# A change to a kernel

A Trainium2 kernel in raw Bass. Each change is traced through the code before it is run; then its result is given, and at the end why.

## The inputs

The reference program's inputs, by name, type and shape:

~~~text
x: float32 [2, 512, 1024]
ctx_4096: float32 [2, 1024, 1024]
L0_attn_Wq: float32 [1024, 1024]
L0_attn_Wk: float32 [1024, 256]
L0_attn_Wv: float32 [1024, 256]
L0_attn_Wo: float32 [1024, 1024]
L0_xattn_x1_scale: float32 [1]
L0_xattn_x1_zp: float32 [1]
L0_xattn_x2_scale: float32 [1]
L0_xattn_x2_zp: float32 [1]
L0_ffn_weight: float32 [1024, 1024]
L0_ffn_bias: float32 [1024]
~~~

## The kernel

This version passes the check below. Parts that the changes do not touch are left out, as marked.

~~~python
from contextlib import ExitStack
import numpy as np
import concourse.bass as bass
import concourse.mybir as mybir
F32 = mybir.dt.float32
F16 = mybir.dt.float16
I16 = mybir.dt.int16
U8 = mybir.dt.uint8
ALU = mybir.AluOpType
ACT = mybir.ActivationFunctionType
AX = mybir.AxisListType
P = 128
B, T, D = 2, 512, 1024
S2 = 1024
HEADS, KV, DH = 32, 8, 32
HG = HEADS // KV
HALF = DH // 2
KT = D // P
TT = T // P
NT = B * TT
# ... lines 21 to 26 stand in the diff
QK_SCALE = 2.0 ** 2
V_SCALE = 2.0 ** 4
P_LOG_SCALE = 12 * float(np.log(2.0))
M_UNIT = 2.0 ** 7
# ... lines 31 to 35 left out
SEG = [0, 512, 1024, 896]
SCORES = 1280
QK_ROWS = 3 * DH
ST_ROWS = QK_ROWS + 2
def build(nc, x, ctx_in, wq, wk, wv, wo, s1, z1, s2, z2, ffn_wt, ffn_b, rope_t, ident_t, half_t, out):
    x_tiles = x.rearrange("b (t p) d -> p (b t) d", p=P)
    out_tiles = out.rearrange("b (t p) d -> p (b t) d", p=P)
    ctx_tiles = ctx_in.rearrange("b (k p) n -> p (b k) n", p=P)
# ... lines 44 to 48 left out
    with ExitStack() as es:
# ... lines 50 to 61 left out
        qstack = sb("qstack", [P, HEADS, T], F16)
        kreg = sb("kreg", [P, NG * T // 2], F32)
        kstack = kreg[:, :].bitcast(F16).rearrange("p (g t) -> p g t", g=NG)
# ... lines 65 to 68 left out
        ident_h, ident_m, mask_s, mask_st = (halves[:, i, :] for i in range(4))
# ... lines 70 to 74 left out
        mt = sb("mt", [P, HG, TT], F32)
        mh = sb("mh", [P, 2, HG * TT], F16)
        mrow = sb("mrow", [2 * HG * TT, P], F16)
# ... lines 78 to 88 left out
        rt1, rt2 = s1reg[:, 5120:5632], s1reg[:, 5632:6144]
        rx = s1reg[:, 6656:7168]
        xhl = s1reg[:, 6144:6656].bitcast(F16).rearrange("p (s n) -> p s n", s=2)
        xres = s1reg[:, 7168:8192].rearrange("p (s n) -> p s n", s=2)
# ... lines 93 to 101 left out
        ctx_st = s1reg[:, 5120:7168].rearrange("p (s n) -> p s n", s=2)
# ... lines 103 to 106 left out
        qtile = wkvf[:, 1280:1792]
        ffn_out = [tmp[:, 0, :], tmp[:, 1, :], stage[:, 2, :], stage[:, 3, :]]
        fw_tiles = wkvf[:, 0:2048].rearrange("p (s n) -> p s n", s=2)
        junk = wkvf[:, 2048:2560].bitcast(F16)
# ... lines 111 to 116 left out
        cbz = kreg[:, 0:2048].rearrange("p (b n) -> p b n", b=B)
        bqm = kreg[:, 2048:3072]
        q1 = kreg[:, 3072:4096].bitcast(F16).rearrange("p (s n) -> p s n", s=2)
        q2 = qstack[:, :, :].rearrange("p h t -> p (h t)").rearrange("p (k n) -> p k n", n=D)
# ... lines 121 to 129 stand in the diff
        xin_in = [sem(f"xin_in{i}") for i in range(4)]
        w_in = [sem(f"w_in{i}") for i in range(2)]
        dve_step = sem("dve_step")
        pool_step = sem("pool_step")
# ... lines 134 to 139 left out
        proj_done, rope_mul = sem("proj_done"), sem("rope_mul")
        rope_x, rope_hi, rope_lo = sem("rope_x"), sem("rope_hi"), sem("rope_lo")
        q_out = sem("q_out")
        scr_written, stack_ready = sem("scr_written"), sem("stack_ready")
        s_done, s_max = sem("s_done"), sem("s_max")
        m_hi, m_ready, mt_done = sem("m_hi"), sem("m_ready"), sem("mt_done")
        mrow_ready, mrow_in = sem("mrow_ready"), sem("mrow_in")
        st_done, e_done, ph_done = sem("st_done"), sem("e_done"), sem("ph_done")
        pl_done = [sem(f"pl_done{j}") for j in range(HG)]
        den_done, pv_done = sem("den_done"), sem("pv_done")
        den_rows, den_inv, den_cols = sem("den_rows"), sem("den_inv"), sem("den_cols")
        o_norm = sem("o_norm")
        ot_hi, ot_lo = sem("ot_hi"), sem("ot_lo")
        xres_in = [sem(f"xres_in{i}") for i in range(2)]
        wo_done, wo_added = sem("wo_done"), sem("wo_added")
        ctx_in = [sem(f"ctx_in{i}") for i in range(2)]
        stage_in = [sem(f"stage_in{i}") for i in range(8)]
        ctx_byte, ctx_done = sem("ctx_byte"), sem("ctx_done")
# ... lines 158 to 165 left out
        par_ready, xn_ready, bias_in = sem("par_ready"), sem("xn_ready"), sem("bias_in")
        acc_done, acc_floor, out_biased = sem("acc_done"), sem("acc_floor"), sem("out_biased")
        out_dve = sem("out_dve")
        out_written = [sem(f"out_written{i}") for i in range(4)]
# ... lines 170 to 181 stand in the diff
            for n in range(2):
                eng.dma_start(wst[:, c % 2, n, :, :],
                              w_src[c][:, P * n:P * n + P].rearrange("(k p) c -> p k c", p=P)).then_inc(w_in[c % 2], 16)
        def weight_parts(c, hl):
# ... lines 186 to 188 left out
                return [(reg[:, hl, tile:tile + 2, :, :].rearrange("p n k c -> p (n k c)"),
                         src.rearrange("p n k c -> p (n k c)"))]
            return [(reg[:, hl, tile + n, :, 64 * f:64 * f + 64].rearrange("p k (h i) -> p k h i", h=HG),
                     src[:, n, :, :].rearrange("p k (h f i) -> p k h f i", h=HG, f=2)[:, :, :, f, :])
# ... lines 193 to 199 stand in the diff
            return base + (0 if t < TT else 1 if t < 6 else 2)
        def p_free(eng, head):
            if head >= SLOTS:
                eng.wait_ge(pv_done, (head - SLOTS) // HG + 1)
        def two_banks(at):
            return ps[:, at:at + 2, :]
# ... lines 206 to 218 left out
        def ft_bits(t):
            return ps[:, ft_bank(t), :].bitcast(I16).rearrange("p (k n) -> p k n", k=KT)
        def half(h):
            return slice(512 * h, 512 * h + 512)
# ... lines 223 to 225 left out
        def _(sp):
            for t in range(TT):
                sp.dma_start(xin[:, t, :], x_tiles[:, t, :]).then_inc(xin_in[t], 16)
            for c in range(2):
                load_weight(sp, c)
            sp.dma_start(rope[:, :, :], rope_t.rearrange("s p t -> p s t")).then_inc(const_in, 16)
            sp.dma_start(halves[:, :, :], half_t.rearrange("s p t -> p s t")).then_inc(const_in, 16)
            for i, v in enumerate((s1, s2, z1, z2)):
                sp.dma_start(qs[:, i:i + 1], v.rearrange("(a n) -> a n", a=1).broadcast_to([P, 1])).then_inc(par_in, 16)
# ... lines 235 to 286 stand in the diff
                sp.wait_ge(wo_added, c - 1)
                sp.dma_start(xres[:, c % 2, :], x_tiles[:, c // 2, 512 * (c % 2):512 * (c % 2) + 512]).then_inc(xres_in[c % 2], 16)
            def output_tile(t):
                sp.wait_ge(out_dve, t + 1)
                sp.dma_start(out_tiles[:, t, :], ffn_out[t % 4]).then_inc(out_written[t % 4], 16)
            sp.wait_ge(pv_done, NG)
            for i in range(4):
                ffn_tile(i)
            sp.dma_start(bqm, ffn_b.rearrange("(a n) -> a n", a=1).broadcast_to([P, D])).then_inc(bias_in, 16)
            residual(9)
            sp.wait_ge(ot_lo, NG)
            for i in range(4, 7):
                ffn_tile(i)
            sp.wait_ge(ctx_byte, 2 * KT)
# ... lines 301 to 305 left out
            for h in range(2):
                sp.wait_ge(out_dve, NT + h)
                sp.dma_start(out_tiles[:, NT - 1, half(h)], ffn_out[3][:, half(h)]).then_inc(out_written[3], 16)
            for i in range(4):
                sp.wait_ge(out_written[i], 48 if i == 3 else 32)
        @block.scalar
        def _(act):
# ... lines 313 to 317 left out
            def xt_high(t):
                for h in range(2):
                    act.wait_ge(xt_done, 2 * t + h + 1)
                    dst = xT[:, 0, KT * (t // TT) + 4 * h:KT * (t // TT) + 4 * h + 4, P * (t % TT):P * (t % TT) + P]
                    nc.scalar.activation(dst, ps[:, 2 * (t % 2) + h, :].rearrange("p (k n) -> p k n", k=4),
                                         ACT.Copy).then_inc(xt_hi, 1)
            def weight_high(c):
                act.wait_ge(w_in[c % 2], 32 * (c // 2 + 1))
                for dst, src in weight_parts(c, 0):
                    nc.scalar.activation(dst, src, ACT.Copy, scale=W_SCALE).then_inc(w_hi, 1)
# ... lines 328 to 340 left out
            def rope_high(n):
                act.wait_ge(rope_x, n + 1)
                if n:
                    act.wait_ge(scr_written, n * 32)
                nc.scalar.activation(xhl[:, 0, :], rx, ACT.Copy).then_inc(rope_hi, 1)
# ... lines 346 to 366 left out
            rope_high(1)
# ... lines 368 to 370 left out
            for n in range(2, 4):
                weight_high(n)
                next_weight(n)
                if n == 2:
                    rope_high(n)
                for t in range(2 * n, 2 * n + 2):
                    v_high(t)
            rope_high(3)
# ... lines 379 to 381 left out
            for n in range(4, 10):
                if n + 2 < NCH:
                    weight_high(n + 2)
                rope_high(n)
                next_weight(n + 2)
            def max_row(G, first=False):
# ... lines 388 to 394 stand in the diff
                    act.wait_ge(pl_done[(j + 2) % HG], G + (j >= 2))
                nc.scalar.activation(ebuf[:, j % 2, :], st_ps[:, 0:SCORES], ACT.Exp, scale=EXP_SCALE,
                                     bias=P_LOG_SCALE).then_inc(e_done, 1)
            def p_high(G, j):
                act.wait_ge(e_done, G * 4 + (j + 1))
                p_free(act, HG * G + j)
                nc.scalar.activation(ph(HG * G + j), ebuf[:, j % 2, :], ACT.Copy).then_inc(ph_done, 1)
            def ot_high(G):
                act.wait_ge(o_norm, G + 1)
                nc.scalar.activation(xT[:, 0, G, :], osum, ACT.Copy).then_inc(ot_hi, 1)
            rope_high(10)
            max_row(0, True)
            rope_high(11)
            act.wait_ge(w_lo, W_AT[NCH])
            def ctx(i, e, visit):
                act.wait_ge(ctx_in[e], visit)
                if not (isinstance(visit, int) and visit == 16):
                    act.wait_ge(ctx_done, i - 1)
                nc.scalar.activation(bytes8[:, e, :], ctx_st[:, e, :], ACT.Identity, scale=qs[:, 5:6],
                                     bias=qs[:, 3:4]).then_inc(ctx_byte, 1)
            def q_copy(G):
                act.wait_ge(proj_done, G + 13)
# ... lines 417 to 445 stand in the diff
                if t < 2:
                    act.wait_ge(ctx_done, 15 + t)
                else:
# ... lines 449 to 451 left out
            def ln_xq(t):
# ... lines 453 to 455 left out
                elif t >= 2:
# ... lines 457 to 459 left out
            def q1_total(t):
# ... lines 461 to 463 left out
                nc.scalar.activation(junk, q1[:, t % 2, :], ACT.Copy, accum_out=ra[:, 0, t:t + 1]).then_inc(q1_sum, 1)
            def q1t_copy(t):
                act.wait_ge(q1t_done, t + 1)
                b, tt = t // TT, t % TT
                nc.scalar.activation(xT[:, 0, KT * b:KT * b + KT, P * tt:P * tt + P],
                                     ps[:, 0, :].bitcast(F16).rearrange("p (k n) -> p k n", k=KT),
                                     ACT.Copy).then_inc(q1t_out, 1)
            def weight_int_high(k):
                if k == 0:
                    act.wait_ge(wo_done, 2 * NT)
# ... lines 474 to 477 left out
                nc.scalar.activation(ffT[:, 0, k, :], fw_bits(k), ACT.Copy).then_inc(fw_hi, 1)
            def ft_high(t):
                act.wait_ge(ft_done, t + 1)
                nc.scalar.activation(ft_dst(t, 0), ft_bits(t), ACT.Copy).then_inc(ft_hi, 1)
# ... lines 482 to 554 left out
        def _(dve):
# ... lines 556 to 560 left out
            def scalars():
# ... lines 562 to 571 left out
                nc.vector.tensor_tensor(qs[:, 17:18], qs[:, 8:9], qs[:, 14:15], ALU.mult).then_inc(par_ready, 1)
# ... lines 573 to 576 left out
            def rstd(i, scale):
                c = ln_cols(i)
                nc.vector.tensor_scalar(rt[:, 0, c], mv[:, c, 1], EPS, None, ALU.add).then_inc(var_ready, 1)
# ... lines 580 to 585 left out
                last = nc.vector.scalar_tensor_tensor(rt[:, 5, c], mv[:, c, 0], -1.0, rt[:, 4, c], ALU.mult, ALU.mult)
                if LN2 <= i < LN3:
                    link(last)
                    link(nc.vector.tensor_scalar(rt[:, 4, c], rt[:, 4, c], qs[:, 4:5], None, ALU.mult))
                    last = nc.vector.tensor_scalar(rt[:, 5, c], rt[:, 5, c], qs[:, 4:5], qs[:, 2:3], ALU.mult, ALU.add)
                last.then_inc(norm_ready, 1)
            def xt_low(t):
                for h in range(2):
                    dve.wait_ge(xt_hi, 2 * t + h + 1)
                    at = (slice(KT * (t // TT) + 4 * h, KT * (t // TT) + 4 * h + 4), slice(P * (t % TT), P * (t % TT) + P))
                    nc.vector.tensor_tensor(xT[:, 1, at[0], at[1]],
                                            ps[:, 2 * (t % 2) + h, :].rearrange("p (k n) -> p k n", k=4),
                                            xT[:, 0, at[0], at[1]], ALU.subtract).then_inc(xt_lo, 1)
            def weight_low(c):
                for n, ((dst, src), (high, _)) in enumerate(zip(weight_parts(c, 1), weight_parts(c, 0))):
                    dve.wait_ge(w_hi, W_AT[c] + n + 1)
                    nc.vector.scalar_tensor_tensor(dst, src, W_SCALE, high, ALU.mult, ALU.subtract).then_inc(w_lo, 1)
            def v_low(t):
                dve.wait_ge(v_hi, t + 1)
                nc.vector.scalar_tensor_tensor(vext[:, t % TT, KV * (t // TT):KV * (t // TT) + KV, DH:2 * DH],
                                               ps[:, 4 + t % 2, 0:256].rearrange("p (k d) -> p k d", k=KV),
                                               V_SCALE / (X_SCALE * W_SCALE), vext[:, t % TT, KV * (t // TT):KV * (t // TT) + KV, 0:DH],
                                               ALU.mult, ALU.subtract).then_inc(v_lo, 1)
            def rotate(n, tile, ready=None):
                dve.wait_ge(*(ready or (proj_done, n + 1)))
                if not (isinstance(n, int) and n == 0):
                    dve.wait_ge(rope_x, n)
# ... lines 613 to 627 stand in the diff
                nc.vector.tensor_scalar(mh[:, 0, :], m, 1.0 / M_UNIT, None, ALU.mult).then_inc(m_hi, 1)
                dve.wait_ge(m_hi, G + 1)
                nc.vector.scalar_tensor_tensor(mh[:, 1, :], m, 1.0 / M_UNIT, mh[:, 0, :], ALU.mult,
                                               ALU.subtract).then_inc(m_ready, 1)
            def p_low(G, j):
                dve.wait_ge(ph_done, G * 4 + (j + 1))
                nc.vector.tensor_tensor(pl(HG * G + j), ebuf[:, j % 2, :], ph(HG * G + j), ALU.subtract).then_inc(pl_done[j], 1)
            def heads_norm(G):
                dve.wait_ge(den_done, G + 1)
                flat_sum = dsum[:, :, :].rearrange("p c r -> p (c r)")
                nc.vector.transpose(flat_sum, ps[:, DEN, :]).then_inc(den_rows, 1)
                dve.wait_ge(den_rows, G + 1)
                nc.vector.reciprocal(dcol[:, :], dsum[:, :, 0]).then_inc(den_inv, 1)
                dve.wait_ge(den_inv, G + 1)
                nc.vector.transpose(flat_sum, dcol[:, :].unsqueeze(2).broadcast_to([P, T // DH, DH])).then_inc(den_cols, 1)
                dve.wait_ge(pv_done, G + 1)
                dve.wait_ge(den_cols, G + 1)
                if G:
                    dve.wait_ge(ot_lo, G)
                nc.vector.tensor_tensor(osum, ps[:, NUM, :], flat_sum, ALU.mult).then_inc(o_norm, 1)
            def wo_add(c, slot, bank, visit):
                dve.wait_ge(wo_done, c + 1)
                dve.wait_ge(xres_in[slot], visit)
                nc.vector.scalar_tensor_tensor(x1[:, :, :].rearrange("p t (h n) -> p (t h) n", h=2)[:, one(c), :],
                                               ps[:, bank:bank + 1, :], 1.0 / (V_SCALE * W_SCALE),
                                               xres[:, slot:slot + 1, :], ALU.mult, ALU.add).then_inc(wo_added, 1)
# ... lines 654 to 681 left out
                    v_low(t)
            weight_low(4)
            weight_low(5)
# ... lines 685 to 732 stand in the diff
                dve.wait_ge(ln_affine, t + 1)
                if t >= 2:
                    dve.wait_ge(q1t_done, t - 1)
# ... lines 736 to 742 left out
            def context_add(t):
                dve.wait_ge(xa_done, t + 1)
                dve.wait_ge(xa_prepared, t + 1)
                nc.vector.scalar_tensor_tensor(x1[:, t, :], flat(ctx_acc(t)), qs[:, 14:15], x1[:, t, :],
                                               ALU.mult, ALU.add).then_inc(xa_added, 1)
            def needs_low(b):
                dve.wait_ge(gram_done, b + 1)
                nc.vector.reduce_max(peak[:, b:b + 1], ps[:, FLAG, 0:P * (b + 1)], AX.X).then_inc(peak_done, 1)
                dve.wait_ge(peak_done, b + 1)
                nc.vector.tensor_scalar(ind[:, b:b + 1], peak[:, b:b + 1], 0.0, None, ALU.is_gt).then_inc(ind_ready, 1)
            def set_flag(b):
                dve.wait_ge(ind_sum, b + 1)
                nc.vector.tensor_copy(flag[:, b:b + 1], ps[:, FLAG, 256 + b:257 + b]).then_inc(flag_ready, 1)
# ... lines 756 to 770 left out
            def layer_out(t):
                dve.wait_ge(acc_floor, t + 1)
                nc.vector.tensor_tensor(out16[:, t % 2, :], acc16[:, t % 2, :], bq16, ALU.add).then_inc(out_biased, 1)
# ... lines 774 to 776 left out
                nc.vector.scalar_tensor_tensor(ffn_out[t % 4], out16[:, t % 2, :], 1.0 / FRAC, x1[:, t, :],
                                               ALU.mult, ALU.add).then_inc(out_dve, 1)
# ... lines 779 to 865 left out
        def _(pool):
            nc.gpsimd.memset(kstack[QK_ROWS:ST_ROWS, :, :], -M_UNIT).then_inc(setup, 1)
            pool.wait_ge(setup, 1)
            def rotated_b(n):
                if n:
                    pool.wait_ge(rope_lo, n)
                pool.wait_ge(rope_mul, n + 1)
                nc.gpsimd.tensor_tensor(rx, rt1, rt2, ALU.add).then_inc(rope_x, 1)
                pool.wait_ge(rope_hi, n + 1)
# ... lines 875 to 887 stand in the diff
                nc.gpsimd.tensor_tensor(pl(HG * G + j), ebuf[:, j % 2, :], ph(HG * G + j), ALU.subtract).then_inc(pl_done[j], 1)
# ... lines 889 to 905 stand in the diff
                steps[0] += 1
                ins.then_inc(pool_step, 1)
                pool.wait_ge(pool_step, steps[0])
            def corrections(t):
# ... lines 910 to 912 left out
                link(nc.gpsimd.tensor_scalar(x1[:, t, :], x1[:, t, :], 1.0, ra[:, 1, t:t + 1], ALU.mult, ALU.add))
                pool.wait_ge(cb_out, t // TT + 1)
                nc.gpsimd.tensor_tensor(x1[:, t, :], x1[:, t, :], cbz[:, t // TT, :], ALU.subtract).then_inc(xa_prepared, 1)
            def weight_int(k):
                pool.wait_ge(stage_in[k], 16)
                if k == 0:
                    pool.wait_ge(pv_done, NG)
                nc.gpsimd.tensor_scalar(fw_bits(k), fw_slot(k), FRAC, 0.0, ALU.mult, ALU.add).then_inc(fw_pool, 1)
# ... lines 921 to 925 left out
        def _(pe):
            mm = nc.tensor.matmul
            def xt(t):
                pe.wait_ge(xn_ready, t + 1)
                for h in range(2):
                    if t >= 2:
                        pe.wait_ge(xt_lo, 2 * (t - 2) + h + 1)
                    for k in range(4):
                        last = nc.tensor.transpose(ps[:, 2 * (t % 2) + h, P * k:P * k + P],
                                                   xin[:, t % TT, P * (4 * h + k):P * (4 * h + k) + P], ident[:, :])
                    last.then_inc(xt_done, 1)
            PAIRS = ((0, 0), (0, 1), (1, 0))
            def project(out_ap, w, b, ks=range(KT)):
                for k in ks:
                    for n, (ws, xs) in enumerate(PAIRS):
                        last = mm(out_ap, w(ws, k), xT[:, xs, KT * b + k, :], start=(k == 0 and n == 0),
                                  stop=(k == KT - 1 and n == 2))
                return last
            def first_k_tile():
                pe.wait_ge(w_hi, W_AT[1])
                pe.wait_ge(xt_hi, NT)
                for n, (ws, xs) in enumerate(PAIRS):
# ... lines 948 to 950 left out
                    for k in range(KT):
                        last = mm(ps[:, FILL, :], wkv[:, ws, 0, k, :], xT[:, xs, k, :], start=(k == 0 and n == 0),
                                  stop=(k == KT - 1 and n == 2))
                last.then_inc(proj_done, 1)
            def k_tile(n):
                if n >= 2:
                    pe.wait_ge(rope_mul, n - 1)
                project(ps[:, FILL - n % 2, :], lambda s, k: wkv[:, s, n % 2, k, :], n // 2).then_inc(proj_done, 1)
            def v_tile(t):
                pe.wait_ge(w_lo, W_AT[2])
                if t >= 2:
                    pe.wait_ge(v_lo, t - 1)
                for k in range(KT):
                    for n, (xs, ws) in enumerate(PAIRS):
# ... lines 965 to 987 stand in the diff
                if not (isinstance(G, int) and G == 0 and j == 0):
                    pe.wait_ge(e_done, G * 4 + j)
                for k in range(TT):
                    n = T - P * k
                    mm(st_ps[:, SEG[k]:SEG[k] + n], kstack[0:ST_ROWS, one(G), P * k:P * k + P],
                       qstack[0:ST_ROWS, one(slot + j), P * k:T], start=True, stop=False)
                    last = mm(st_ps[:, SEG[k]:SEG[k] + P], ident_m, mask_st, start=False, stop=True)
                last.then_inc(st_done, 1)
            def values(G):
                for j in range(HG):
                    pe.wait_ge(pl_done[j], G + 1)
# ... lines 999 to 1004 stand in the diff
                        for j in range(HG):
                            last = mm(ps[DH * j:DH * j + DH, bank, P * k:T], weight(k), part(HG * G + j)[:, SEG[k]:SEG[k] + n],
                                      start=(first and k == 0), stop=(final and k == TT - 1))
                    return last
                product(DEN, ph, lambda k: ones_h[:, 0:DH], True, False)
                product(DEN, pl, lambda k: ones_h[:, 0:DH], False, True).then_inc(den_done, 1)
                product(NUM, ph, lambda k: vext[:, k, G, 0:DH], True, False)
                product(NUM, ph, lambda k: vext[:, k, G, DH:2 * DH], False, False)
                product(NUM, pl, lambda k: vext[:, k, G, 0:DH], False, True).then_inc(pv_done, 1)
# ... lines 1014 to 1029 left out
            for n in range(4, 12):
                pe.wait_ge(w_lo, W_AT[2 + (n - 4) // 2 + 1])
                pe.wait_ge(rope_mul, n - 1)
                for half in range(2):
                    last = project(ps[:, FILL - n % 2, :], lambda s, k: wq_sb[:, s, n - 4, k, :], 0, range(4 * half, 4 * half + 4))
# ... lines 1035 to 1112 stand in the diff
                if t:
                    pe.wait_ge(q1t_out, t)
                for k in range(KT):
                    last = nc.tensor.transpose(ps[:, 0, :].bitcast(F16)[:, P * k:P * k + P],
                                               q1[:, t % 2, P * k:P * k + P], ident_h)
                last.then_inc(q1t_done, 1)
            def column_sums(b):
                pe.wait_ge(ctx_done, KT * (b + 1))
# ... lines 1121 to 1127 stand in the diff
                        last = mm(two_banks(4)[:, h, :], ones_h[:, :], q2[:, KT * b + k, 512 * h:512 * h + 512],
                                  start=(k == 0), stop=(k == KT - 1))
                last.then_inc(cb_done, 1)
            def context(t):
                b, at = t // TT, slice(P * (t % TT), P * (t % TT) + P)
# ... lines 1133 to 1135 left out
                elif t == TT:
                    pe.wait_ge(wo_added, 2 * NT)
                else:
                    pe.wait_ge(xa_added, t if t < TT else t - 1)
                for k in range(KT):
                    for h in range(2):
                        last = mm(ctx_acc(t)[:, h, :], xT[:, 0, KT * b + k, at], q2[:, KT * b + k, 512 * h:512 * h + 512],
                                  start=(k == 0), stop=(k == KT - 1))
                last.then_inc(xa_done, 1)
            def xqt(t):
# ... lines 1146 to 1148 left out
                bits = xq16[:, t % 2, :].bitcast(F16)
                for k in range(KT):
                    last = nc.tensor.transpose(ps[:, ft_bank(t), :].bitcast(F16)[:, P * k:P * k + P],
                                               bits[:, P * k:P * k + P], ident_h)
                last.then_inc(ft_done, 1)
# ... lines 1154 to 1168 left out
            def sum_flags(b):
                pe.wait_ge(ind_ready, b + 1)
                mm(ps[:, FLAG, 256 + b:257 + b], ones_h[:, :], ind[:, b:b + 1], start=True, stop=True).then_inc(ind_sum, 1)
            def product(t, k, xs, ws, halves=range(2), **kw):
                b, at = t // TT, slice(P * (t % TT), P * (t % TT) + P)
                for h in halves:
                    last = mm(ffn_acc(t)[:, h, :], xT[:, xs, KT * b + k, at], ffT[:, ws, k, 512 * h:512 * h + 512], **kw)
# ... lines 1176 to 1289 left out
~~~

## The check

Each version is built for the chip and then run in the instruction-level simulator with its race detector on. The run must end, and the outputs must be finite and agree with the reference within bounds. A version can fail by a data race, a semaphore race, a deadlock, NaN or inf, wrong values, a read of memory that it has not written, or a refusal by the build. The simulator fills memory that was never written with NaN and refuses most reads of bytes that still belong to an earlier tile.

## Change 1, to the kernel above

~~~diff
--- before.py
+++ after.py
@@ -21,6 +21,7 @@
 NG = B * KV
 VW = 2 * DH
 SLOTS = 6
+UNITS = 11
 EPS = 1e-5
 X_SCALE = 2.0 ** 6
 W_SCALE = 2.0 ** 8
@@ -121,9 +122,8 @@
         ps = es.enter_context(nc.psum_tensor("ps", [P, 8, 512], F32))
         st_ps = ps[:, 0:3, :].rearrange("p a n -> p (a n)")
         NUM, DEN, FILL, FLAG = 5, 6, 7, 0
-        def mt_ps(G):
-            bank = NUM if G == 0 else DEN
-            return ps[:, bank, :].bitcast(F16)[0:2 * HG * TT, 0:P]
+        def mt_ps():
+            return ps[:, NUM, :].bitcast(F16)[0:2 * HG * TT, 0:P]
         scr = nc.dram_tensor("rope_scratch", (NG + 4, HG, 2, HALF, 2, T), F16, kind="Internal").ap()
         ident_in, const_in = sem("ident_in"), sem("const_in")
         par_in = sem("par_in")
@@ -170,12 +170,19 @@
         gram_done = sem("gram_done")
         peak_done, ind_ready, ind_sum, flag_ready = sem("peak_done"), sem("ind_ready"), sem("ind_sum"), sem("flag_ready")
         block = es.enter_context(nc.Block())
-        def attention_c(body):
-            for g in range(KV):
-                body(g, g, g > 0, True)
-        def attention_d(body):
-            for g in range(KV):
-                body(KV + g, g, True, g < KV - 1, g // 2, g % 2)
+        FILLED = 5
+        def unit(n):
+            G, u = divmod(n, UNITS)
+            if u < 4:
+                return G, 3, (u,)
+            if u < 8:
+                return G, 2, (u - 4,)
+            if u < 10:
+                return G, 1, (2 * (u - 8), 2 * (u - 8) + 1)
+            return G, 0, tuple(range(HG))
+        def ahead(G, i):
+            n = UNITS * (G + 1) + FILLED + i
+            return (n,) if n < UNITS * NG else ()
         def one(i):
             return bass.ds(i, 1)
         def load_weight(eng, c):
@@ -193,7 +200,8 @@
                     for n in range(2) for f in range(2)]
         def ln_cols(i):
             return slice(*LN_STEPS[i])
-        FIRST_SCORES = {(8, 0): (0,), (8, 1): (1,), (9, 0): (2, 3), (9, 1): (4,), (10, 0): (5, 6), (10, 1): (7,)}
+        FIRST_SCORES = {(8, 0): (0,), (8, 1): (1,), (9, 0): (2, 3), (9, 1): (4, 5), (10, 0): (6, 7), (10, 1): (8, 9, 10),
+                        (11, 1): (11, 12, 13, 14, 15)}
         LN_STEPS = [(0, 2), (2, 4), (4, 6), (6, 8), (0, 4), (4, 6), (6, 8), (0, 4), (4, 6), (6, 8)]
         LN2, LN2_45, LN2_67, LN3, LN3_45, LN3_67 = range(4, 10)
         def ln_step(base, t):
@@ -235,52 +243,60 @@
             for t in range(TT):
                 sp.wait_ge(xt_done, 2 * t + 2)
                 sp.dma_start(xin[:, t, :], x_tiles[:, TT + t, :]).then_inc(xin_in[t], 16)
-            def to_stack(n, to, slot, parts):
+            def to_scratch(n):
                 def write(f):
                     sp.dma_start(scr[one(n), :, f, :, :, :].rearrange("a h i s t -> (a h) i (s t)"),
                                  xhl[64 * f:64 * f + 64, :, :]).then_inc(scr_written, 16)
                 sp.wait_ge(rope_lo, n + 1)
                 write(0)
-                if not (isinstance(n, int) and n == 0):
+                if n:
                     sp.wait_ge(stack_ready, n * 48)
                 write(1)
+            def from_scratch(n, to, slot, parts):
                 sp.wait_ge(scr_written, n * 32 + 32)
                 for part, hl in enumerate(parts):
                     sp.dma_start(to[DH * part:DH * part + DH, bass.ds(slot, HG), :],
                                  scr[one(n), :, :, :, hl, :].rearrange("a h f i t -> (a f i) h t")).then_inc(stack_ready, 16)
-            def k_stack(n):
-                to_stack(n, kstack, HG * n, (0, 1, 0))
-            def q_stack(n, g):
-                to_stack(n, qstack, g * HG, (0, 0, 1))
+            def q_stack(n):
+                to_scratch(n)
+                from_scratch(n, qstack, (n - 4) % KV * HG, (0, 0, 1))
             for n in range(4):
-                k_stack(n)
-            with sp.Fori(0, 6) as g:
-                q_stack(g + 4, g)
-            def maxima(G, slot):
+                to_scratch(n)
+                from_scratch(n, kstack, HG * n, (0, 1, 0))
+            for n in range(4, 10):
+                q_stack(n)
+            def maxima(G):
                 sp.wait_ge(mrow_ready, G + 1)
-                sp.dma_start(qstack[QK_ROWS:ST_ROWS, bass.ds(slot, HG), :], mrow[:, :]).then_inc(mrow_in, 16)
-            maxima(0, 0)
-            q_stack(10, 6)
-            q_stack(11, 7)
-            def body_c(G, g, tail, ahead):
-                maxima(G + 1, (g + 1) * HG if not (isinstance(g, int) and g == KV - 1) else 0)
-                q_stack(G + 12, g)
-            attention_c(body_c)
-            for u in range(2):
-                sp.dma_start(xres[:, u, :], x_tiles[:, 0, 512 * u:512 * u + 512]).then_inc(xres_in[u], 16)
-            def body_d(G, g, tail, ahead, p, u):
-                if ahead:
-                    maxima(G + 1, (g + 1) * HG)
-                if not (isinstance(g, int) and g == 0):
+                sp.dma_start(qstack[QK_ROWS:ST_ROWS, bass.ds(G % KV * HG, HG), :], mrow[:, :]).then_inc(mrow_in, 16)
+            def residual_b0(c):
+                sp.dma_start(xres[:, c % 2, :], x_tiles[:, c // 2, 512 * (c % 2):512 * (c % 2) + 512]).then_inc(xres_in[c % 2], 16)
+            maxima(0)
+            q_stack(10)
+            q_stack(11)
+            for G in range(NG - 1):
+                if 1 <= G <= KV:
+                    to_scratch(G + 11)
+                maxima(G + 1)
+                if 1 <= G <= KV:
+                    sp.wait_ge(st_done, HG * G)
+                    from_scratch(G + 11, qstack, (G - 1) * HG, (0, 0, 1))
+                g = G - KV
+                if g == 0:
+                    residual_b0(0)
+                    residual_b0(1)
+                    sp.wait_ge(scr_written, 32 * (NG + 4))
+                if g >= 1:
                     sp.wait_ge(wo_added, g)
-                    v = 1 - u
-                    sp.dma_start(xres[:, v:v + 1, :], x_tiles[:, one(p + u), 512 * v:512 * v + 512]).then_inc(xres_in[v], 16)
-                for e in range(2):
-                    if not (isinstance(g, int) and g == 0):
+                    residual_b0(g + 1)
+                for e in range(2 if g >= 0 else 0):
+                    if g:
                         sp.wait_ge(ctx_byte, g * 2 + (e - 1))
                     sp.dma_start(ctx_st[:, e:e + 1, :], ctx_tiles[:, one(g * 2 + e), :]).then_inc(ctx_in[e], 16)
-            sp.wait_ge(scr_written, 32 * (NG + 4))
-            attention_d(body_d)
+            sp.wait_ge(wo_added, KV - 1)
+            residual_b0(KV)
+            for e in range(2):
+                sp.wait_ge(ctx_byte, 2 * KV - 2 + (e - 1))
+                sp.dma_start(ctx_st[:, e:e + 1, :], ctx_tiles[:, one(2 * KV - 2 + e), :]).then_inc(ctx_in[e], 16)
             def ffn_tile(i):
                 sp.dma_start(fw_slot(i), ffn_tiles[:, i, :]).then_inc(stage_in[i], 16)
             def residual(c):
@@ -388,7 +404,7 @@
                 act.wait_ge(mt_done, G + 1)
                 if not first:
                     act.wait_ge(mrow_in, G * 16)
-                nc.scalar.activation(mrow[:, :], mt_ps(G), ACT.Copy).then_inc(mrow_ready, 1)
+                nc.scalar.activation(mrow[:, :], mt_ps(), ACT.Copy).then_inc(mrow_ready, 1)
             def exp(G, j):
                 act.wait_ge(st_done, G * 4 + (j + 1))
                 if G or j >= 2:
@@ -417,29 +433,30 @@
                 if not (isinstance(G, int) and G == 0):
                     act.wait_ge(rope_mul, G + 12)
                 nc.scalar.activation(qtile, ps[:, FILL, :], ACT.Copy).then_inc(q_out, 1)
-            def body(G, g, tail, ahead, p=None, u=None):
-                context = p is not None and not (isinstance(g, int) and g == 0)
+            for G in range(NG):
+                g = G - KV
+                if g == 0:
+                    act.wait_ge(par_ready, 1)
                 exp(G, 0)
                 p_high(G, 0)
-                if context:
-                    ctx(g * 2 - 2, 0, g * 16)
                 exp(G, 1)
                 p_high(G, 1)
+                if g >= 1:
+                    ctx(g * 2 - 2, 0, g * 16)
+                if 1 <= G <= KV:
+                    rope_high(G + 11)
                 exp(G, 2)
+                if g < 0:
+                    q_copy(G)
                 p_high(G, 2)
-                if tail:
+                if G:
                     ot_high(G - 1)
-                if ahead:
+                exp(G, 3)
+                if G < NG - 1:
                     max_row(G + 1)
-                if p is None:
-                    q_copy(G)
-                if context:
+                p_high(G, 3)
+                if g >= 1:
                     ctx(g * 2 - 1, 1, g * 16)
-                exp(G, 3)
-                p_high(G, 3)
-            attention_c(body)
-            act.wait_ge(par_ready, 1)
-            attention_d(body)
             ot_high(NG - 1)
             def ln_q1(t):
                 act.wait_ge(norm_ready, ln_step(LN2, t) + 1)
@@ -613,15 +630,16 @@
                 nc.vector.tensor_tensor(rt1, tile, rope[:, 0, :], ALU.mult)
                 nc.vector.tensor_tensor(rt2[0:64, :], tile[64:128, :], rope[64:128, 1, :], ALU.mult)
                 nc.vector.tensor_tensor(rt2[64:128, :], tile[0:64, :], rope[0:64, 1, :], ALU.mult).then_inc(rope_mul, 1)
-            def scores_max(G, i):
-                qt, hp = TT - 1 - i // 2, i % 2
-                if not (isinstance(G, int) and G == 0) and i == 0:
+            def scores_max(n):
+                G, qt, heads = unit(n)
+                if n and n % UNITS == 0:
                     dve.wait_ge(m_ready, G)
-                for e in range(2):
-                    dve.wait_ge(s_done, G * 16 + (2 * i + e + 1))
-                    nc.vector.reduce_max(mt[:, 2 * hp + e, qt:qt + 1], ps[:, 3 + e, 0:P * (qt + 1)], AX.X).then_inc(s_max, 1)
+                dve.wait_ge(s_done, n + 1)
+                w = P * (qt + 1)
+                nc.vector.reduce_max(mt[:, heads[0]:heads[-1] + 1, qt:qt + 1],
+                                     ps[:, 3 + n % 2, 0:w * len(heads)].rearrange("p (h n) -> p h n", n=w), AX.X).then_inc(s_max, 1)
             def split_max(G):
-                dve.wait_ge(s_max, G * 16 + 16)
+                dve.wait_ge(s_max, UNITS * (G + 1))
                 if not (isinstance(G, int) and G == 0):
                     dve.wait_ge(mt_done, G)
                 m = mt[:, :, :].rearrange("p h t -> p (h t)")
@@ -685,48 +703,45 @@
             scalars()
             for n in range(4, 11):
                 for i in FIRST_SCORES.get((n, 0), ()) + FIRST_SCORES.get((n, 1), ()):
-                    scores_max(0, i)
+                    scores_max(i)
                 if n == 10:
                     split_max(0)
                 rotate_b(n)
                 if n + 2 < NCH:
                     weight_low(n + 2)
             rotate_b(11)
+            for i in FIRST_SCORES[(11, 1)]:
+                scores_max(i)
             def ctx(i, e):
                 dve.wait_ge(ctx_byte, i + 1)
                 nc.vector.tensor_scalar(q2[:, one(i), :], bytes8[:, e:e + 1, :], qs[:, 7:8], None,
                                         ALU.subtract).then_inc(ctx_done, 1)
-            def attention(G, g, tail, ahead, context, late=lambda: None, middle=lambda: None):
-                def ahead_max(*i):
-                    for k in i if ahead else ():
-                        scores_max(G + 1, k)
-                ahead_max(0, 1)
-                p_low(G, 0)
-                ahead_max(2, 3)
-                ahead_max(4)
-                ahead_max(5)
-                middle()
-                if tail:
+            def maxes(G, first, last):
+                for i in range(first, last):
+                    for n in ahead(G, i):
+                        scores_max(n)
+            for G in range(NG):
+                g = G - KV
+                maxes(G, 0, 3)
+                if g <= 0:
+                    p_low(G, 0)
+                maxes(G, 3, 4)
+                if G:
                     heads_norm(G - 1)
-                ahead_max(6, 7)
-                if ahead:
+                if g >= 1:
+                    wo_add(g - 1, (g - 1) % 2, FILL, 16 * ((g - 1) // 2 + 1))
+                maxes(G, 4, 6)
+                if G < NG - 1:
                     split_max(G + 1)
-                if G < KV:
-                    p_low(G, 2)
-                late()
-                if context:
+                maxes(G, 6, 8)
+                if g < 0:
+                    rotate(G + 12, qtile, (q_out, G + 1))
+                if g >= 1:
                     dve.wait_ge(st_done, G * 4)
                     ctx(g * 2 - 2, 0)
+                maxes(G, 8, 11)
+                if g >= 1:
                     ctx(g * 2 - 1, 1)
-            def body_c(G, g, tail, ahead):
-                attention(G, g, tail, ahead, False, late=lambda: rotate(G + 12, qtile, (q_out, G + 1)))
-            def body_d(G, g, tail, ahead, p, u):
-                later = not (isinstance(g, int) and g == 0)
-                def previous_chunk():
-                    wo_add(g - 1, 1 - u, FILL, (p + u) * 16)
-                attention(G, g, tail, ahead, later, middle=previous_chunk if later else lambda: None)
-            attention_c(body_c)
-            attention_d(body_d)
             wo_add(7, 1, FILL, 64)
             heads_norm(NG - 1)
             def q1_zero_point(t):
@@ -875,13 +890,12 @@
                 nc.gpsimd.tensor_tensor(xhl[:, 1, :], rx, xhl[:, 0, :], ALU.subtract).then_inc(rope_lo, 1)
             for n in range(12):
                 rotated_b(n)
-            def rotated(n):
+            def rotated_sum(n):
+                pool.wait_ge(rope_lo, n)
                 pool.wait_ge(rope_mul, n + 1)
-                pool.wait_ge(scr_written, n * 32)
-                nc.gpsimd.tensor_tensor(xhl[:, 0, :], rt1, rt2, ALU.add).then_inc(rope_hi, 1)
-                pool.wait_ge(rope_lo, n)
                 nc.gpsimd.tensor_tensor(rx, rt1, rt2, ALU.add).then_inc(rope_x, 1)
-                pool.wait_ge(rope_x, n + 1)
+            def rotated_low(n):
+                pool.wait_ge(rope_hi, n + 1)
                 nc.gpsimd.tensor_tensor(xhl[:, 1, :], rx, xhl[:, 0, :], ALU.subtract).then_inc(rope_lo, 1)
             def p_low(G, j):
                 pool.wait_ge(ph_done, G * 4 + (j + 1))
@@ -889,17 +903,18 @@
             def ot_low(G):
                 pool.wait_ge(ot_hi, G + 1)
                 nc.gpsimd.tensor_tensor(xT[:, 1, G, :], osum, xT[:, 0, G, :], ALU.subtract).then_inc(ot_lo, 1)
-            def body(G, g, tail, ahead, p=None, u=None):
+            for G in range(NG):
+                if 1 <= G <= KV:
+                    rotated_sum(G + 11)
+                if G > KV:
+                    p_low(G, 0)
                 p_low(G, 1)
-                if p is not None:
-                    p_low(G, 2)
-                if tail:
+                if 1 <= G <= KV:
+                    rotated_low(G + 11)
+                p_low(G, 2)
+                if G:
                     ot_low(G - 1)
                 p_low(G, 3)
-                if p is None:
-                    rotated(G + 12)
-            attention_c(body)
-            attention_d(body)
             ot_low(NG - 1)
             steps = [0]
             def link(ins):
@@ -965,23 +980,23 @@
                         last = mm(ps[:, 4 + t % 2, 0:256], xT[:, xs, KT * (t // TT) + k, P * (t % TT):P * (t % TT) + P],
                                   wkv[:, ws, 2:4, k, :], start=(k == 0 and n == 0), stop=(k == KT - 1 and n == 2))
                 last.then_inc(v_done, 1)
-            def scores(G, slot, i):
-                qt, hp = TT - 1 - i // 2, i % 2
-                if i == 0:
+            def scores(n):
+                G, qt, heads = unit(n)
+                if n % UNITS == 0:
                     pe.wait_ge(stack_ready, G * 48 + 240)
-                for e in range(2):
-                    if not (isinstance(G, int) and G == 0 and i == 0):
-                        pe.wait_ge(s_max, G * 16 + (2 * i + e - 1))
-                    mm(ps[:, 3 + e, 0:P * (qt + 1)], qstack[0:QK_ROWS, one(slot + (2 * hp + e)), P * qt:P * qt + P],
-                       kstack[0:QK_ROWS, one(G), 0:P * (qt + 1)], start=True, stop=False)
-                    mm(ps[:, 3 + e, P * qt:P * (qt + 1)], ident_m, mask_s, start=False, stop=True).then_inc(s_done, 1)
+                if n >= 2:
+                    pe.wait_ge(s_max, n - 1)
+                w = P * (qt + 1)
+                for i, h in enumerate(heads):
+                    mm(ps[:, 3 + n % 2, w * i:w * i + w], qstack[0:QK_ROWS, one(G % KV * HG + h), P * qt:P * qt + P],
+                       kstack[0:QK_ROWS, one(G), 0:w], start=True, stop=False)
+                    last = mm(ps[:, 3 + n % 2, w * i + P * qt:w * i + w], ident_m, mask_s, start=False, stop=True)
+                last.then_inc(s_done, 1)
             def max_transpose(G):
                 pe.wait_ge(m_ready, G + 1)
-                if isinstance(G, int) and G == 1:
-                    pe.wait_ge(rope_mul, 12)
                 if G >= 2:
-                    pe.wait_ge(den_rows, G - 1)
-                nc.tensor.transpose(mt_ps(G), mh[:, :, :].rearrange("p s n -> p (s n)"), ident_h).then_inc(mt_done, 1)
+                    pe.wait_ge(o_norm, G - 1)
+                nc.tensor.transpose(mt_ps(), mh[:, :, :].rearrange("p s n -> p (s n)"), ident_h).then_inc(mt_done, 1)
             def scores_t(G, slot, j):
                 if j == 0:
                     pe.wait_ge(mrow_in, G * 16 + 16)
@@ -999,6 +1014,8 @@
                 pe.wait_ge(mrow_ready, min(G + 2, NG))
                 if G:
                     pe.wait_ge(o_norm, G)
+                else:
+                    pe.wait_ge(rope_mul, 12)
                 def product(bank, part, weight, first, final):
                     for k in range(TT):
                         n = T - P * k
@@ -1035,78 +1052,73 @@
                     if half == 1:
                         last.then_inc(proj_done, 1)
                     for i in FIRST_SCORES.get((n, half), ()):
-                        scores(0, 0, i)
+                        scores(i)
                     if n == 11 and half == 0:
                         max_transpose(0)
-            def attention(G, g, tail, ahead, filler):
-                last_g = isinstance(g, int) and g == KV - 1
-                slot, nxt = g * HG, (0 if last_g else (g + 1) * HG)
-                def ahead_scores(i):
-                    if ahead:
-                        scores(G + 1, nxt, i)
-                scores_t(G, slot, 0)
-                filler(0)
-                ahead_scores(0)
-                filler(1)
-                ahead_scores(1)
-                scores_t(G, slot, 1)
-                if tail:
-                    values(G - 1)
-                ahead_scores(2)
-                filler(2)
-                ahead_scores(3)
-                filler(3)
-                ahead_scores(4)
-                ahead_scores(5)
-                scores_t(G, slot, 2)
-                ahead_scores(6)
-                filler(4)
-                ahead_scores(7)
-                if ahead:
-                    max_transpose(G + 1)
-                filler(5)
-                scores_t(G, slot, 3)
-                filler(6)
-                filler(7)
+            def score_units(G, first, last):
+                for i in range(first, last):
+                    for n in ahead(G, i):
+                        scores(n)
             def q_project(g, ks):
                 return project(ps[:, FILL:FILL + 1, :], lambda s, k: wq_sb[:, s, one(g), k, :], 1, ks)
-            def body_c(G, g, tail, ahead):
-                def filler(part):
-                    if part < 6:
-                        last = q_project(g, (part + 2,))
-                        if part == 5:
-                            last.then_inc(proj_done, 1)
-                    elif not (isinstance(g, int) and g == KV - 1):
-                        if part == 6:
-                            pe.wait_ge(q_out, G + 1)
-                        q_project(g + 1, (part - 6,))
-                attention(G, g, tail, ahead, filler)
             def output(bank, b, t, h, ks):
                 for k in ks:
                     for n, (os, ws) in enumerate(PAIRS):
                         last = mm(ps[:, bank, :], xT[:, os, KT * b + k, t], wo_sb[:, ws, 4 * h:4 * h + 4, k, :],
                                   start=(k == 0 and n == 0), stop=(k == KT - 1 and n == 2))
                 return last
-            def body_d(G, g, tail, ahead, p, u):
-                def filler(part):
-                    k = (part + 4) % 8
-                    if part >= 4:
-                        if part == 4:
-                            pe.wait_ge(ot_lo, KV)
+            def filler(G, part):
+                c = G if part >= 2 else G - 1
+                k = (part - 2) % 8
+                if c < KV - 1:
+                    if part == 2:
+                        pe.wait_ge(q_out, c + 1)
+                    last = q_project(c + 1, (k,))
+                    if part == 1:
+                        last.then_inc(proj_done, 1)
+                elif c >= KV:
+                    chunk = c - KV
+                    if part == 2:
+                        if chunk:
+                            pe.wait_ge(wo_added, chunk)
+                        else:
                             pe.wait_ge(q_out, KV)
-                            if not (isinstance(g, int) and g == 0):
-                                pe.wait_ge(wo_added, g)
-                        output(FILL, 0, bass.ds(p * P, P), u, (k,))
-                    elif not (isinstance(g, int) and g == 0):
-                        last = output(FILL, 0, bass.ds((p + (u - 1)) * P, P), 1 - u, (k,))
-                        if part == 3:
-                            last.then_inc(wo_done, 1)
-                attention(G, g, tail, ahead, filler)
+                            pe.wait_ge(ot_lo, KV - 1)
+                    if part == 1 and chunk == 0:
+                        pe.wait_ge(ot_lo, KV)
+                    last = output(FILL, 0, slice(P * (chunk // 2), P * (chunk // 2) + P), chunk % 2, (k,))
+                    if part == 1:
+                        last.then_inc(wo_done, 1)
             pe.wait_ge(rope_mul, 11)
-            q_project(0, range(0, 2))
-            attention_c(body_c)
-            attention_d(body_d)
-            output(FILL, 0, slice(T - P, T), 1, range(4, 8)).then_inc(wo_done, 1)
+            q_project(0, range(0, 6))
+            for G in range(NG):
+                scores_t(G, G % KV * HG, 0)
+                score_units(G, 0, 1)
+                filler(G, 0)
+                score_units(G, 1, 3)
+                scores_t(G, G % KV * HG, 1)
+                score_units(G, 3, 4)
+                if G:
+                    values(G - 1)
+                scores_t(G, G % KV * HG, 2)
+                score_units(G, 4, 5)
+                filler(G, 1)
+                score_units(G, 5, 6)
+                scores_t(G, G % KV * HG, 3)
+                score_units(G, 6, 7)
+                filler(G, 2)
+                if G < NG - 1:
+                    max_transpose(G + 1)
+                score_units(G, 7, 8)
+                filler(G, 3)
+                score_units(G, 8, 9)
+                for part in range(4, 7):
+                    filler(G, part)
+                score_units(G, 9, 10)
+                filler(G, 7)
+                score_units(G, 10, 11)
+            filler(NG, 0)
+            filler(NG, 1)
             values(NG - 1)
             def q1t(t):
                 pe.wait_ge(q1_done, t + 1)
@@ -1121,7 +1133,7 @@
                 if b:
                     pe.wait_ge(cb_out, b)
                 else:
-                    pe.wait_ge(s_max, 16 * NG)
+                    pe.wait_ge(s_max, UNITS * NG)
                     pe.wait_ge(o_norm, NG)
                 for h in range(2):
                     for k in range(KT):
~~~

### Trace

1. The hunks in order.
 - `UNITS = 11` is new.
 - `mt_ps` always uses bank NUM=5.
 - `attention_c` and `attention_d` give way to `unit`, `ahead` and `FILLED = 5`.
 - `FIRST_SCORES` holds unit numbers 0..15 and gains (11,1).
 - SP: `to_stack` splits into `to_scratch` and `from_scratch` (scr, xhl, qstack, scr_written, stack_ready). The maxima, xres and ctx_st loads are unrolled.
 - ACT: unrolled body; pool's xhl high half moves to ACT `rope_high`; `max_row` moves after `exp(G, 3)`.
 - DVE: `scores_max(n)` over banks 3/4 with 3-D reduces, and a new order. Pool now does `p_low(G, 2)` always and `p_low(G, 0)` from G=9.
 - PE: `scores(n)`, `max_transpose`, a rope_mul wait in `values`, `filler`, and a new order.
 - `column_sums` waits s_max 176.

2. Units. u 0..3 have w=512, one head. u 4..7 have w=384. u 8 and 9 have two heads at w=256, which is 512 columns. u 10 has four heads at w=128, again 512. All fit one bank. Over a group each of 16 `mt` entries is written once. Can the second head's `start=True` in a bank spoil the first? The Trainium skill (PSUM) says first_mm clears bits, not data. Head 0's mask matmul has already been added, and nothing adds to those columns later. Closed. The reduce reads [P,h,w] into [P,h,1], in PSUM to SBUF on DVE, which is legal.

3. Unit coverage. Before the loop units 0..15 run. `ahead(G, i)` gives 11(G+1)+5+i: G=0 gives 16..26, G=13 gives 159..169, G=14 gives 170..175, and G=15 none. The total is 176, matching `UNITS * NG`. Bank reuse: `pe.wait_ge(s_max, n - 1)` means unit n-2 was reduced. `mt` reuse: n=11 waits m_ready 1, and n=22 (G=0, i=6) waits m_ready 2, given by `split_max(1)` just before `maxes(G, 6, 8)`. Closed.

4. Startup. DVE at n=10 reduces units 6..10, so s_max is 11 and `split_max(0)` passes. PE issues these during and after projecting 10, which needs rope_mul 9. Then `max_transpose(0)` finds m_ready 1. Unit 13 waits s_max 12, from DVE after `rotate_b(11)`, which needs proj_done 12. PE issued that before unit 11. Unit 11 wants stack_ready 288, which is six stacks (0..5). No cycle.

5. Bank 5, now shared by every maxima transpose and NUM. Can `max_transpose(G+1)` overwrite values(G-1)? It follows them on PE and waits `o_norm, G` (argument G+1), which is heads_norm(G-1) having read NUM. For argument 1 no values precede. Does it overwrite the prior transpose before ACT reads it? `scores_t(G, ..., 0)` waited mrow_in 16G+16, which follows max_row(G). Do values(G) overwrite transpose G+1? They wait `mrow_ready, min(G + 2, NG)`. Bank 6: values(0) waits rope_mul 12, the last read of projection 11. Closed.

6. Rope for n=12..19. DVE rotates n=G+12 in iteration G (0..7). Pool `rotated_sum(G+11)` waits rope_lo n and rope_mul n+1. ACT `rope_high` waits rope_x n+1 and scr_written 32n. Pool `rotated_low` waits rope_hi n+1, which orders rx (through ACT's rope_x wait) and also xhl[1] against the scratch DMAs. DVE overwriting rt1/rt2 waits rope_x n. Middle trip n=15, G=4: DVE rotated in iteration 3 after q_out 4, and nothing there waits for iteration 4. Closed.

7. qstack overwrite. `from_scratch(G+11)` writes slot G-1 after `st_done, HG * G`, so groups 0..G-1 are finished. The group's last score units precede on PE. First readers: group 8 waits stack_ready 624 = 13*48, group 15 waits 960 = 20*48. DMA counts cannot mix, because `write(1)` of the next n waits stack_ready 48n and its `from_scratch` comes later. maxima(8) to slot 0 in iteration 7 follows the iteration-6 wait st_done 24. maxima(15), slot 7, follows st_done 32. Closed.

8. FILL bank 7. Before the loop k=0..5 of projection 0 follow rope_mul 11. G=0 parts 0 and 1 give k=6,7 and proj_done 13. Part 2 waits q_out 1, from `q_copy(0)` which waits proj_done 13. G=7 parts 0 and 1 finish projection 7 with proj_done 20; parts 2..7 do nothing, nor do G=8 parts 0 and 1. G=8 part 2 starts chunk 0 with q_out 8 and ot_lo 7, covering k=0..6; part 1 of G=9 waits ot_lo 8 for k=7. Each later chunk waits wo_added. `filler(NG, 0)` and `(NG, 1)` end chunk 7, and `wo_add(7, 1, FILL, 64)` follows. Closed.

9. Is there a cycle in one iteration, for instance G=9? PE issues units 0..2, st1, unit 3, values(8), st2, unit 4, filler 1, unit 5, st3, unit 6, filler 2 (wo_added 1), transpose. DVE takes units 0..3, heads_norm(8), wo_add(0), units 4 and 5, split. Unit 6 needs the reduce of unit 4, after wo_add(0), whose wo_done came at filler 1, earlier on PE. ACT `p_high(G, 2)` needs pv_done G, from values(G-1), before st2. `exp(G, 2)` needs pl_done[0] G+1, which Pool gives first. `exp(G, 3)` precedes `max_row(G+1)`, so st3 before the transpose suits it. Pool's `p_low(G, 3)` waits on ACT only. No cycle.

10. pl_done[0] changes incrementer from DVE (G≤8) to Pool (G≥9). Could Pool's increment meet a wait early? `exp(8, 2)` waits pl_done[0]≥9 before ACT makes ph_done 37 possible. Ordered. pl_done[2] comes from Pool alone.

11. xres and ctx. Chunks 0 and 1 load at G=8; chunk g+1 waits wo_added g. After the loop chunk 8 waits 7, and `residual(9)` waits 8. ctx_st overlays rt1..rx, and the load waits scr_written 640, after rope_lo 20. The pair at g waits ctx_byte 2g-1 and 2g; the tail waits 13 and 14 for tiles 14 and 15. q2 tiles 2g-2 and 2g-1 cover slot g-1, released by `st_done, G * 4`. ACT's visit 16 at g=1 skips ctx_done only for both first slots. Closed.

12. The `scores_t` head, the `ctx` tail and the `pl` slot map are left out; their printed callers keep compatible counts. The riskiest new access is the transpose into bank 5 every group, closed by `pe.wait_ge(o_norm, G - 1)` and the mrow_ready wait in `values`. No fault was found; the forecast is a pass, with remaining risk in a wait in unprinted lines.

Verdict before the run: it passes the check (chance of passing: 85 in 100).

### Result

The version passed the check. It also gave the right result on a Trainium2 chip.

## Why change 1 passed

A near version failed with a data race:

~~~text
PsumBankConflict: PSUM bank conflict (core 0): Activation READ(ps) and the earlier PE WRITE(ps) both use PSUM bank 2, partitions 0-31, and nothing orders them: the earlier instruction is PE instruction #671 and engine Activation is only synchronized with PE instructions through #665.
Prior Instruction I-3721 :  PE Matmult wait:S[mrow_ready]>=1 out=[dt.float16@ps_set+2560:[[8192, 32], [1, 128]]] in=[dt.float16@halves_set:[[512, 128], [1, 128]], dt.float16@mh_set:[[32, 128], [1, 32]]] start_tensor_calc=True stop_tensor_calc=True is_transpose=True tile_size=(128, 32) tile_position=(0, 0)  update:S[mt_done]++1
[cut]
~~~

From that version to this one:

~~~diff
--- before.py
+++ after.py
@@ -124,5 +124,5 @@
         NUM, DEN, FILL, FLAG = 5, 6, 7, 0
         def mt_ps():
-            return ps[:, 2, :].bitcast(F16)[0:2 * HG * TT, 512:512 + P]
+            return ps[:, NUM, :].bitcast(F16)[0:2 * HG * TT, 0:P]
         scr = nc.dram_tensor("rope_scratch", (NG + 4, HG, 2, HALF, 2, T), F16, kind="Internal").ap()
         ident_in, const_in = sem("ident_in"), sem("const_in")
@@ -995,6 +995,6 @@
             def max_transpose(G):
                 pe.wait_ge(m_ready, G + 1)
-                if G:
-                    pe.wait_ge(mrow_ready, G)
+                if G >= 2:
+                    pe.wait_ge(o_norm, G - 1)
                 nc.tensor.transpose(mt_ps(), mh[:, :, :].rearrange("p s n -> p (s n)"), ident_h).then_inc(mt_done, 1)
             def scores_t(G, slot, j):
@@ -1012,4 +1012,5 @@
                 for j in range(HG):
                     pe.wait_ge(pl_done[j], G + 1)
+                pe.wait_ge(mrow_ready, min(G + 2, NG))
                 if G:
                     pe.wait_ge(o_norm, G)
~~~

The easiest place to break is the home of the maxima transpose. PE issues `max_transpose(G + 1)` after `scores_t(G, ..., 3)`, while ACT runs `exp(G, 3)` before `max_row(G + 1)`. `exp` reads `st_ps[:, 0:SCORES]`, which reaches into bank 2.

The near version put the transpose at `ps[:, 2, :]`, columns 512 up, and waited only on `m_ready` and `mrow_ready`. Its columns are disjoint from the scores, but the bank is the same. The message shows PE #671, waiting `mrow_ready>=1`, so `max_transpose(1)`. ACT was ordered only through #665. Two matmuls of unit 22 and three of `filler(0, 2)` lie between, so #665 is likely the last of `scores_t(0, ..., 3)` and the reader `exp(0, 3)`.

The rule, from the message and the Trainium skill's PSUM page, is that two engines must be ordered per bank and quadrant, not per address.

Here `ps[:, NUM, :]` is bank 5, which `exp` never reads. `pe.wait_ge(o_norm, G - 1)` orders the transpose after `heads_norm` read bank 5. `pe.wait_ge(mrow_ready, min(G + 2, NG))` keeps `values` off it until ACT has copied the maxima. `mrow_in` in `scores_t` orders one transpose after the previous copy.

The trace in hindsight. The forecast was right. Step 5 decided it: it ordered the maxima transposes and the NUM products in bank 5 with `o_norm`, `mrow_in` and `mrow_ready`. It did not say that `exp(G, 3)` may run beside the transpose, which is what the near version exposes.

Step 12 is false in part in "The `scores_t` head, the `ctx` tail and the `pl` slot map are left out". The `scores_t` head is printed, with waits `mrow_in` at `G * 16 + 16` and `e_done` at `G * 4 + j`. The other two are indeed left out: the `pl` slot map, and the calls of `ctx` on ACT and DVE for tiles 14 and 15.

The remaining doubt, "a wait in unprinted lines", is settled by the pass and the chip result.

To carry over. When a PSUM scratch result is placed or its reader moved, list every engine that touches that whole bank between its write and its copy, including reads of other columns, and find the semaphore that orders each.
